# A change to a kernel

A Trainium2 kernel in raw Bass. Each change is traced through the code before it is run; then its result is given, and at the end why.

## The reference

~~~python
import numpy as np
import jax
import jax.numpy as jnp
def _softmax(x, axis=-1):
    return jax.nn.softmax(x, axis=axis)
def _gelu(x):
    return jax.nn.gelu(x, approximate=True)
def _silu(x):
    return jax.nn.silu(x)
def _sigmoid(x):
    return jax.nn.sigmoid(x)
def _layernorm(x, axis=-1, eps=1e-05):
    m = jnp.mean(x, axis=axis, keepdims=True)
    v = jnp.var(x, axis=axis, keepdims=True)
    return (x - m) / jnp.sqrt(v + eps)
def _scatter_add(tgt, idx, src, axis=0):
    return tgt.at[idx].add(src)
def _segment_sum(src, seg, n):
    return jax.ops.segment_sum(src, seg, n)
kernel_name = 'mk_sandwich_d1_jaxref_r4_3dfba7'
def setup_inputs(seed: int=0):
    np.random.seed(seed)
    _w = jnp.asarray
    def _L0_attn_setup():
        import jax, jax.numpy as jnp
        import numpy as np
        import math
        EMBED_DIM = 512
        NUM_HEADS = 16
        HEAD_DIM = EMBED_DIM // NUM_HEADS
        SCALE = 1.0 / math.sqrt(HEAD_DIM)
        _BASE = 2.0 ** (-2.0 ** (-(math.log2(NUM_HEADS) - 3)))
        ALIBI_SLOPES = np.array([_BASE ** i for i in range(1, NUM_HEADS + 1)], dtype=np.float32)
        key = jax.random.key(seed)
        ks = jax.random.split(key, 7)
        B, L, D, R_KV, R_Q = (2, 512, EMBED_DIM, 128, 384)
        std = 0.02
        return {'hidden_states': jax.random.normal(ks[0], (B, L, D), jnp.float32), 'Wq_down': jax.random.normal(ks[1], (R_Q, D), jnp.float32) * std, 'Wq_up': jax.random.normal(ks[2], (NUM_HEADS * HEAD_DIM, R_Q), jnp.float32) * std, 'Wkv_down': jax.random.normal(ks[3], (R_KV, D), jnp.float32) * std, 'k_up': jax.random.normal(ks[4], (NUM_HEADS, R_KV, HEAD_DIM), jnp.float32) * std, 'v_up': jax.random.normal(ks[5], (NUM_HEADS, R_KV, HEAD_DIM), jnp.float32) * std, 'Wo': jax.random.normal(ks[6], (D, D), jnp.float32) * std}
    _L0_attn_in = _L0_attn_setup()
    def _L0_ffn_setup():
        import jax, jax.numpy as jnp
        import numpy as np
        _FP4_LUT = jnp.array([0.0, 0.5, 1.0, 1.5, 2.0, 3.0, 4.0, 6.0, -0.0, -0.5, -1.0, -1.5, -2.0, -3.0, -4.0, -6.0], dtype=jnp.float32)
        GROUP_SIZE = 128
        EPS = 1e-06
        def _dequant_fp4(packed_i32, scales_f16, group_size):
            out_f, in_p = packed_i32.shape
            w = packed_i32.astype(jnp.uint32)
            shifts = jnp.arange(8, dtype=jnp.uint32) * 4
            nib = w[:, :, None] >> shifts & jnp.uint32(15)
            vals = _FP4_LUT[nib.astype(jnp.int32)].reshape(out_f, in_p * 8)
            s = scales_f16.astype(jnp.float32).T
            s_full = jnp.repeat(s, group_size, axis=1)
            return vals * s_full
        key = jax.random.key(seed)
        k1, k2, k3, k4, k5 = jax.random.split(key, 5)
        B, S, H, I = (4, 512, 512, 1408)
        x = jax.random.normal(k1, (B, S, H), dtype=jnp.float32)
        gate_up_packed = jax.random.randint(k2, (2 * I, H // 8), 0, 2147483647, dtype=jnp.int32)
        gate_up_scales = jax.random.uniform(k3, (H // GROUP_SIZE, 2 * I), dtype=jnp.float32).astype(jnp.float16)
        down_packed = jax.random.randint(k4, (H, I // 8), 0, 2147483647, dtype=jnp.int32)
        down_scales = jax.random.uniform(k5, (I // GROUP_SIZE, H), dtype=jnp.float32).astype(jnp.float16)
        return {'x': x, 'gate_up_packed': gate_up_packed, 'gate_up_scales': gate_up_scales, 'down_packed': down_packed, 'down_scales': down_scales}
    _L0_ffn_in = _L0_ffn_setup()
    _d = {'L0_attn_hidden_states': _L0_attn_in['hidden_states'], 'L0_attn_Wq_down': _L0_attn_in['Wq_down'], 'L0_attn_Wq_up': _L0_attn_in['Wq_up'], 'L0_attn_Wkv_down': _L0_attn_in['Wkv_down'], 'L0_attn_k_up': _L0_attn_in['k_up'], 'L0_attn_v_up': _L0_attn_in['v_up'], 'L0_attn_Wo': _L0_attn_in['Wo'], 'L0_ffn_gate_up_packed': _L0_ffn_in['gate_up_packed'], 'L0_ffn_gate_up_scales': _L0_ffn_in['gate_up_scales'], 'L0_ffn_down_packed': _L0_ffn_in['down_packed'], 'L0_ffn_down_scales': _L0_ffn_in['down_scales']}
    _x0 = _d['L0_attn_hidden_states']
    _d['L0_attn_hidden_states'] = jax.random.normal(jax.random.fold_in(jax.random.key(seed), 1), (16, 512, 512), dtype=_x0.dtype)
    del _x0
    return _d
def reference(L0_attn_hidden_states, L0_attn_Wq_down, L0_attn_Wq_up, L0_attn_Wkv_down, L0_attn_k_up, L0_attn_v_up, L0_attn_Wo, L0_ffn_gate_up_packed, L0_ffn_gate_up_scales, L0_ffn_down_packed, L0_ffn_down_scales):
    def _L0_attn_ref(hidden_states, Wq_down, Wq_up, Wkv_down, k_up, v_up, Wo):
        import jax, jax.numpy as jnp
        import numpy as np
        import math
        EMBED_DIM = 512
        NUM_HEADS = 16
        HEAD_DIM = EMBED_DIM // NUM_HEADS
        SCALE = 1.0 / math.sqrt(HEAD_DIM)
        _BASE = 2.0 ** (-2.0 ** (-(math.log2(NUM_HEADS) - 3)))
        ALIBI_SLOPES = np.array([_BASE ** i for i in range(1, NUM_HEADS + 1)], dtype=np.float32)
        B, L, D = hidden_states.shape
        q = hidden_states @ Wq_down.T @ Wq_up.T
        q = q.reshape(B, L, NUM_HEADS, HEAD_DIM).transpose(0, 2, 1, 3)
        c = hidden_states @ Wkv_down.T
        k = jnp.einsum('bsr,hrd->bhsd', c, k_up)
        v = jnp.einsum('bsr,hrd->bhsd', c, v_up)
        scores = jnp.einsum('bhqd,bhkd->bhqk', q, k) * SCALE
        pos = jnp.arange(L)
        dist = jnp.abs(pos[:, None] - pos[None, :]).astype(jnp.float32)
        slopes = jnp.asarray(ALIBI_SLOPES)
        scores = scores - slopes[None, :, None, None] * dist[None, None, :, :]
        causal = pos[:, None] >= pos[None, :]
        scores = jnp.where(causal[None, None], scores, -jnp.inf)
        attn = jax.nn.softmax(scores.astype(jnp.float32), axis=-1).astype(scores.dtype)
        out = jnp.einsum('bhqk,bhkd->bhqd', attn, v)
        out = out.transpose(0, 2, 1, 3).reshape(B, L, D)
        return out @ Wo.T
    def _L0_ffn_ref(x, gate_up_packed, gate_up_scales, down_packed, down_scales):
        import jax, jax.numpy as jnp
        import numpy as np
        _FP4_LUT = jnp.array([0.0, 0.5, 1.0, 1.5, 2.0, 3.0, 4.0, 6.0, -0.0, -0.5, -1.0, -1.5, -2.0, -3.0, -4.0, -6.0], dtype=jnp.float32)
        GROUP_SIZE = 128
        EPS = 1e-06
        def _dequant_fp4(packed_i32, scales_f16, group_size):
            out_f, in_p = packed_i32.shape
            w = packed_i32.astype(jnp.uint32)
            shifts = jnp.arange(8, dtype=jnp.uint32) * 4
            nib = w[:, :, None] >> shifts & jnp.uint32(15)
            vals = _FP4_LUT[nib.astype(jnp.int32)].reshape(out_f, in_p * 8)
            s = scales_f16.astype(jnp.float32).T
            s_full = jnp.repeat(s, group_size, axis=1)
            return vals * s_full
        I = gate_up_packed.shape[0] // 2
        w_gu = _dequant_fp4(gate_up_packed, gate_up_scales, GROUP_SIZE)
        w_down = _dequant_fp4(down_packed, down_scales, GROUP_SIZE)
        gate_up = jnp.einsum('bsh,oh->bso', x, w_gu)
        gate, up = (gate_up[..., :I], gate_up[..., I:])
        h = jax.nn.silu(gate) * up
        y = jnp.einsum('bsi,hi->bsh', h, w_down)
        rms = jnp.sqrt(jnp.mean(y * y, axis=-1, keepdims=True) + EPS)
        return y / rms
    x = L0_attn_hidden_states
    x = x + _layernorm(_L0_attn_ref(_layernorm(x, axis=-1), L0_attn_Wq_down, L0_attn_Wq_up, L0_attn_Wkv_down, L0_attn_k_up, L0_attn_v_up, L0_attn_Wo), axis=-1)
    x = x + _layernorm(_L0_ffn_ref(_layernorm(x, axis=-1), L0_ffn_gate_up_packed, L0_ffn_gate_up_scales, L0_ffn_down_packed, L0_ffn_down_scales), axis=-1)
    return x
_drawn_inputs = setup_inputs
def setup_inputs(seed=0):
    import zlib
    import numpy as np
    out = dict(_drawn_inputs(seed))
    spreads = {}
    factors = {'L0_attn_Wq_down': 4.225, 'L0_attn_Wq_up': 4.171, 'L0_attn_k_up': 4.197}
    for name, (base, spread) in spreads.items():
        noise = np.random.default_rng([zlib.crc32(name.encode()), seed]).standard_normal(out[name].shape)
        drawn = base * np.exp(spread * noise) if base else spread * noise
        out[name] = jnp.asarray(drawn.astype(out[name].dtype))
    for name, factor in factors.items():
        out[name] = (out[name] * factor).astype(out[name].dtype)
    return out
~~~

## The kernel

This version passes the check below. Parts that the changes do not touch are left out, as marked.

~~~python
from contextlib import ExitStack
import concourse.bass as bass
import numpy as np
from concourse import mybir
B, L, D = 16, 512, 512
H, HD = 16, 32
RQ, RKV = 384, 128
I = 1408
P = 128
NT = L // P
KC = D // P
HG = P // HD
NG = H // HG
MI = I // P
GROUPS = D // P
UNITS = 2 * MI + MI
S_X, S_W, S_WQ, S_W4 = 2.0 ** 4, 2.0 ** 8, 2.0 ** 6, 2.0 ** 6
S_C, S_QK, S_V, S_H = 2.0 ** 4, 2.0 ** 4, 2.0 ** 6, 2.0 ** -8
S_SCORE = S_QK * S_QK
ROW_MAX = 1024.0
FP8_SCALE = 2.0 ** 6
EPS, RMS_EPS = 1e-5, 1e-6
COUNTS = {
    "dense": (0, 13, 43, 43), "freev": (0, 9, 31, 31), "freea": (0, 4, 12, 12), "spare": (0, 4, 8, 8),
    "sparefree": (0, 4, 8, 8), "hi": (0, 13, 17, 17),
    "mx": (0, 64, 64, 64), "low": (0, 64, 64, 64), "rowsum": (0, 64, 64, 64), "ln": (0, 2, 2, 2), "mh": (0, 2, 2, 2),
    "mt": (0, 2, 2, 2), "mrowc": (0, 2, 2, 2), "mrow": (0, 96, 96, 96),
    "st": (0, 64, 64, 64), "exp": (0, 64, 64, 64), "pv": (0, 16, 16, 16),
    "oh": (0, 4, 4, 4), "ol": (0, 4, 4, 4), "kstk": (0, 192, 192, 192), "qstk0": (0, 192, 192, 192), "qstk1": (0, 192, 192, 192), "xin": (16, 16, 16, 0),
    "xres": (64, 0, 64, 64), "ln1": (4, 4, 4, 0), "ve": (1, 1, 7, 6), "rs": (1, 1, 7, 6),
    "z2": (0, 0, 4, 4), "add2": (0, 0, 4, 4), "ln3": (0, 0, 4, 4), "yn": (0, 0, 4, 4),
    "po": (0, 0, 4, 4), "out0": (16, 0, 32, 32), "out1": (16, 0, 32, 32), "tanh": (0, 0, 11, 11), "hh": (0, 0, 11, 11),
    "hl": (0, 0, 11, 11), "chain": (8, 16, 48, 40),
}
ATT_JOBS = {"C": 0, "Q": 1, "K": 3, "Q1": 7, "V": 9}
BOTH_JOBS = {"WO": 0, "C": 4, "Q": 5, "K": 7, "Q1": 11, "V": 13, "F": 17, "D": 17 + 2 * MI}
FFN_JOBS = {"WO": 0, "F": 4, "D": 4 + 2 * MI}
TAKES = {"WO": "a", "C": "v", "Q": "v", "K": "v", "Q1": "v", "V": "a", "F": "v", "D": "a"}
HALF = H * NT // 2
AHEAD = 46
SLOTS = ([((2 * s, 2 * s + 1), ()) for s in range(AHEAD // 2)] +
         [((AHEAD + s,), (s,)) for s in range(H * NT - AHEAD)] +
         [((), (H * NT - AHEAD + 2 * s, H * NT - AHEAD + 2 * s + 1)) for s in range(AHEAD // 2)])
NS = len(SLOTS)
LN_SPLIT, LN_ROWS, LN_COPY = (18, 42), (19, 43), (20, 44)
LN1_SLOT = 45
BEHIND = 2
THREE = 18
X_STAGES = 2
V_FIRST = 2
GU_PRODUCTS = 3 * KC
D_PRODUCTS = 3 * MI
D_FIRST = 18
F_FIRST = 30
D_TAIL = 12
PER_SLOT = [8] * (AHEAD // 2) + [5] * (H * NT - AHEAD) + [3.5] * (AHEAD // 2)
LN_AT = (16, 40)
PER_SLOT[17], PER_SLOT[18], PER_SLOT[41] = 11, 10, 11
UP_PRODUCTS = 2 * MI * GU_PRODUCTS
ALL_PRODUCTS = UP_PRODUCTS + NT * D_PRODUCTS
def cut(slot):
    todo = ALL_PRODUCTS - D_TAIL - F_FIRST
    return F_FIRST + int(todo * sum(PER_SLOT[:slot]) / sum(PER_SLOT) + 0.5)
def done(products):
    return next((s for s in range(NS) if cut(s + 1) >= products), NS) if products > F_FIRST else -2
def up_done(m, up):
    return done(GU_PRODUCTS * (2 * m + up + 1))
def down_done(i):
    return done(UP_PRODUCTS + (D_PRODUCTS + D_FIRST, 2 * D_PRODUCTS, 3 * D_PRODUCTS, 4 * D_PRODUCTS)[i])
def layer_program(nc, x, wq_down, wq_up_t, wkv_down_t, k_up_t, v_up_t, wo_t, gu_packed, gu_scales,
                  dn_packed, dn_scales, aug_q, aug_k, tri, eye32, eye16, eye_big, out):
    f32, f16, bf16 = mybir.dt.float32, mybir.dt.float16, mybir.dt.bfloat16
    i32, fp8 = mybir.dt.int32, mybir.dt.float8e4
    ACT, ALU = mybir.ActivationFunctionType, mybir.AluOpType
    ctx = ExitStack()
    with ctx:
        def sb(name, shape, dt):
            return ctx.enter_context(nc.sbuf_tensor(name, shape, dt))
# ... lines 79 to 90 left out
        qst = sb("qst", [P, H, L], f16)
        kst = sb("kst", [P, H, L], f16)
# ... lines 93 to 106 left out
        GUW, DNW = 2 * MI * (D // 8), KC * (I // 8)
        W = GUW + DNW
# ... lines 109 to 117 left out
        raw_wqu = qf[:, 3 * D:6 * D].rearrange("p (a b) -> p a b", a=3)
        raw_kup = qf[:, 6 * D:7 * D]
        raw_vup = qf[:, 7 * D:8 * D]
        raw_wkv = kf[:, 0:D].rearrange("p (a b) -> p a b", a=KC)
        raw_wo = kf[:, D:5 * D].rearrange("p (a b) -> p a b", a=KC)
        SC0, NSC = 5 * W + 4 * D, 2 * MI * GROUPS + KC * MI
        sc16 = arena[:, SC0:SC0 + NSC // 2].bitcast(f16)
        sc32 = arena[:, SC0 + NSC // 2:SC0 + NSC // 2 + NSC]
        mmax = sb("mmax", [P, L], bf16)
        tri_sb = sb("tri_sb", [P, P], f16)
        id32 = sb("id32", [P, P], f32)
        id16 = sb("id16", [P, P], f16)
        idbig = sb("idbig", [P, P], f16)
        ones = sb("ones", [P, HD], f32)
        ncol = sb("ncol", [P, H * NT], f32)
        scol = sb("scol", [P, H * NT], f32)
        lcol = sb("lcol", [P, H * NT], f32)
        mh = sb("mh", [P, 2, 3 * HALF], f16)
        mrow = sb("mrow", [3 * HALF, 2, P], f16)
        half = sb("half", [P, NT], f32)
        st6 = {n: sb("st6_" + n, [P, NT, 6], f32) for n in ("ln1", "ln2", "ln3", "lo")}
        mv = {n: sb("mv_" + n, [P, NT, 2], f32) for n in ("ln1", "ln2", "ln3", "lo")}
        ve = {n: sb("ve_" + n, [P, NT], f32) for n in ("ln1", "ln2", "ln3", "lo")}
        rs = {n: sb("rs_" + n, [P, NT], f32) for n in ("ln1", "ln2", "ln3", "lo")}
        def ps(name):
            return ctx.enter_context(nc.psum_tensor(name, [P, 512], f32))
# ... lines 144 to 149 left out
        probs = (prob, xin, x2t.rearrange("p s a b -> p (s a b)").bitcast(f32).rearrange("p (a b) -> p a b", a=HG))
        def prob_of(s):
            return probs[0 if s % 2 == 0 else 1 if s < X_STAGES else 2]
        def st_bank(e):
            return score[e % 2] if e < THREE else (score + low_bank[1:])[e % 3]
        def mx_bank(k):
            return spare[k % 4] if k < AHEAD else low_bank[k % 2]
        sem = {n: ctx.enter_context(nc.semaphore("s_" + n)) for n in COUNTS}
        s_w = ctx.enter_context(nc.semaphore("s_w"))
        s_w4 = ctx.enter_context(nc.semaphore("s_w4"))
        s_const = ctx.enter_context(nc.semaphore("s_const"))
        s_aug = ctx.enter_context(nc.semaphore("s_aug"))
        s_passed_v = ctx.enter_context(nc.semaphore("s_passed_v"))
        s_passed_t = ctx.enter_context(nc.semaphore("s_passed_t"))
        s_mask = ctx.enter_context(nc.semaphore("s_mask"))
        s_ones = ctx.enter_context(nc.semaphore("s_ones"))
        s_half = ctx.enter_context(nc.semaphore("s_half"))
        s_bits = ctx.enter_context(nc.semaphore("s_bits"))
        s_prep_mm = ctx.enter_context(nc.semaphore("s_prep_mm"))
        s_prep_hi = ctx.enter_context(nc.semaphore("s_prep_hi"))
        s_prep_lo = ctx.enter_context(nc.semaphore("s_prep_lo"))
        s_raw_hi = ctx.enter_context(nc.semaphore("s_raw_hi"))
        s_raw_lo = ctx.enter_context(nc.semaphore("s_raw_lo"))
        s_blk_a = ctx.enter_context(nc.semaphore("s_blk_a"))
        s_blk_v = ctx.enter_context(nc.semaphore("s_blk_v"))
        def val(name, t, k):
            pre, n0, nb, n_last = COUNTS[name]
            if isinstance(t, int) and t == 0:
                return pre + k
            if isinstance(t, int) and t == B:
                return pre + n0 + nb * (B - 2) + n_last + k
            return nb * t + (pre + n0 - nb + k)
        def jobs(t):
            if isinstance(t, int) and t == 0:
                return ATT_JOBS
            return FFN_JOBS if isinstance(t, int) and t == B else BOTH_JOBS
        def job_f(t, m, up):
            return jobs(t)["F"] + 2 * m + up
        def job_q(t, g):
            return jobs(t)["Q"] + g if g < 2 else jobs(t)["Q1"] + g - 2
# ... lines 190 to 212 left out
        def unit_dst(u, s):
            if u < 2 * MI:
                return wgu[:, s, :, P * u:P * u + P]
            return wdn[:, s, u - 2 * MI, :].rearrange("p (a b) -> p a b", a=4)
        block = ctx.enter_context(nc.Block())
        @block.tensor
        def _(pe):
            def open_job(t, n):
# ... lines 221 to 227 left out
                elif not (isinstance(t, int) and t == 0):
                    if n == 3:
                        pe.wait_ge(sem["ol"], val("ol", t, 0))
                    else:
                        taken(pe, t, n - 3)
            def products(dst, tt, first=True, last=True):
                for k, (w, a) in enumerate(tt):
                    ins = nc.tensor.matmul(dst, w, a, start=first and k == 0, stop=last and k == len(tt) - 1)
                return ins
            def transposes(c, src):
                for i in range(NT):
                    ins = nc.tensor.transpose(spare[c][:, P * i:P * i + P], src(i), id32[:, :])
                ins.then_inc(sem["spare"], 1)
            def prepare():
                pe.wait_ge(s_const, 64)
                pe.wait_ge(s_ones, 1)
                pe.wait_ge(s_w, 96)
                for c in range(KC):
                    for r in range(3):
                        ins = nc.tensor.matmul(wide_dense[c][:, :], raw_wqd[:, r, P * c:P * c + P], raw_wqu[:, r, :],
                                               start=r == 0, stop=r == 2)
                    ins.then_inc(s_prep_mm, 1)
                for u in range(UNITS):
                    pe.wait_ge(s_prep_lo, u + 1)
                    pe.wait_ge(s_blk_v if u % 2 else s_blk_a, 4 * (u // 2) + 4)
                    for g in range(4):
                        ins = nc.tensor.transpose(wide_dense[u % 4][:, P * g:P * g + P], wblk[:, u % 4, g, :], id32[:, :])
                    ins.then_inc(s_prep_mm, 1)
                pe.wait_ge(s_prep_lo, KC + UNITS)
                pe.wait_ge(s_raw_lo, 4)
            def step(t, att, ffn, nxt):
                j = jobs(t)
                if att:
                    pe.wait_ge(sem["ln1"], val("ln1", t, 0) if not (isinstance(t, int) and t == 0) else 4)
                    for c in range(KC):
                        transposes(c, lambda i: xin[:, i, P * c:P * c + P])
                if ffn:
                    for part, (lo, hi) in enumerate(((0, 3 * (NG - 1)), (3 * (NG - 1), 3 * NG))):
                        pe.wait_ge(sem["ol"], val("ol", t, part - 1))
                        for i in range(NT):
# ... lines 268 to 272 left out
                            if part == 1:
                                ins.then_inc(sem["dense"], 1)
                if att:
                    pe.wait_ge(sem["sparefree"], val("sparefree", t, 4))
# ... lines 277 to 350 left out
                def lse_rows(part):
                    dst = (psO, low_bank[0])[part]
                    pe.wait_ge(sem["mh"], val("mh", t, part + 1))
                    nc.tensor.transpose(dst[0:3 * HALF, 0:P // 2].bitcast(f16), mh[:, part, :],
                                        id16[:, :]).then_inc(sem["mt"], 1)
                def maximum(k):
                    h, i = k // NT, k % NT
# ... lines 358 to 363 left out
                    nc.tensor.matmul(mx_bank(k)[:, 0:P * (i + 1)], qst[0:P - 3, h, P * i:P * i + P],
                                     kst[0:P - 3, h, 0:P * (i + 1)], start=True, stop=True).then_inc(sem["mx"], 1)
                def transposed(e):
                    s, a = e // HG, e % HG
                    h, kt = HG * (s // NT) + a, s % NT
                    wide = L - P * kt
                    if e == 0 or e == HALF:
                        pe.wait_ge(sem["mrow"], val("mrow", t, 48 if e == 0 else 96))
                    if e == THREE + 2:
                        pe.wait_ge(sem["rowsum"], val("rowsum", t, H * NT))
                    elif e >= 2:
                        pe.wait_ge(sem["exp"], val("exp", t, e - 1 if e < THREE + 2 else e - 2))
                    nc.tensor.matmul(st_bank(e)[:, 0:wide], kst[:, h, P * kt:P * kt + P],
                                     qst[:, h, P * kt:L], start=True, stop=False)
                    nc.tensor.matmul(st_bank(e)[:, 0:P], idbig[:, :], tri_sb[:, :],
                                     start=False, stop=True).then_inc(sem["st"], 1)
                def values(s):
                    g, kt = s // NT, s % NT
                    wide = L - P * kt
                    pe.wait_ge(sem["exp"], val("exp", t, HG * s + HG))
                    if kt == 0 and g > 0:
                        pe.wait_ge(sem["ol"], val("ol", t, g))
                    for a in range(HG):
                        ins = nc.tensor.matmul(psO[HD * a:HD * a + HD, P * kt:L],
                                               v[:, kt, HD * (HG * g + a):HD * (HG * g + a) + HD],
                                               prob_of(s)[:, a, 0:wide], start=kt == 0, stop=kt == NT - 1)
                    ins.then_inc(sem["pv"], 1)
                if not att:
                    for m in range(MI):
# ... lines 393 to 403 left out
                for slot, (low_tiles, exp_tiles) in enumerate(SLOTS):
                    for k in low_tiles:
                        maximum(k)
                    for e in exp_tiles:
                        transposed(e)
                    if ffn:
                        run(cut(slot), cut(slot + 1))
                    for part in range(2):
                        if slot == LN_ROWS[part]:
                            lse_rows(part)
                    for e in exp_tiles:
                        if e % HG == (HG - 1 + BEHIND) % HG and e >= HG - 1 + BEHIND:
                            values((e - BEHIND) // HG)
                values(NG * NT - 1)
                if ffn:
                    run(cut(NS), ALL_PRODUCTS)
            prepare()
            step(0, True, False, True)
            for t in range(1, B):
                step(t, True, True, t < B - 1)
            step(B, False, True, False)
        @block.scalar
        def _(act):
            def prepare():
                act.wait_ge(s_w, 96)
                for n, (dst, src) in enumerate(((kup[:, 0, :], raw_kup), (vup[:, 0, :], raw_vup),
                                                (wkv[:, 0, :, :], raw_wkv), (wo[:, 0, :, :], raw_wo))):
                    nc.scalar.activation(dst, src, ACT.Copy, scale=S_W).then_inc(s_raw_hi, 1)
                def dequantise(u):
                    act.wait_ge(s_bits, 7)
                    if u >= 4:
                        act.wait_ge(s_prep_mm, KC + u - 3)
                    for g in range(4):
                        src, k = block_of(u, g)
                        nc.scalar.activation(wblk[:, u % 4, g, :].rearrange("p (j e) -> p e j", e=2), src, ACT.Copy,
                                             scale=sc32[:, k:k + 1]).then_inc(s_blk_a, 1)
                def high(n, dst, src, scale):
                    act.wait_ge(s_prep_mm, n + 1)
                    nc.scalar.activation(dst, src, ACT.Copy, scale=scale).then_inc(s_prep_hi, 1)
                for c in range(KC):
                    high(c, wq[:, 0, c, :], wide_dense[c][:, :], S_WQ)
                dequantise(0)
                for u in range(UNITS):
                    if u % 2 == 1 and u + 1 < UNITS:
                        dequantise(u + 1)
                    high(KC + u, unit_dst(u, 0), wide_dense[u % 4][:, :].rearrange("p (a b) -> p a b", a=4), 1.0)
            def step(t, att, ffn, nxt):
                j = jobs(t)
                n_spare = [0]
                def high(n, dst, scale):
                    act.wait_ge(sem["dense"], val("dense", t, n + 1))
                    nc.scalar.activation(dst, bank(t, n)[:, :], ACT.Copy, scale=scale).then_inc(sem["hi"], 1)
                def high_spare(c, dst, scale):
                    n_spare[0] += 1
                    act.wait_ge(sem["spare"], val("spare", t, n_spare[0]))
                    nc.scalar.activation(dst, spare[c][:, :], ACT.Copy, scale=scale).then_inc(sem["hi"], 1)
# ... lines 460 to 466 left out
                def o_high(g):
                    act.wait_ge(sem["pv"], val("pv", t, NT * g + NT))
                    nc.scalar.activation(ot[:, 0, g, :], psO[:, :], ACT.Copy).then_inc(sem["oh"], 1)
# ... lines 470 to 478 left out
                def row_copy(part):
                    act.wait_ge(sem["mt"], val("mt", t, part + 1))
                    nc.scalar.activation(mrow[:, part, :], (psO, low_bank[0])[part][0:3 * HALF, 0:P // 2].bitcast(f16), ACT.Copy
                                         ).then_inc(sem["mrowc"], 1)
# ... lines 483 to 526 left out
                for slot, (low_tiles, exp_tiles) in enumerate(SLOTS):
                    for e in exp_tiles:
                        wide = L - P * (e // HG % NT)
                        act.wait_ge(sem["st"], val("st", t, e + 1))
                        nc.scalar.activation(prob_of(e // HG)[:, e % HG, 0:wide], st_bank(e)[:, 0:wide], ACT.Exp,
                                             scale=1.0 / S_SCORE).then_inc(sem["exp"], 1)
                    for k in low_tiles:
                        row_sum(k)
                    for part in range(2):
                        if slot == LN_COPY[part]:
                            row_copy(part)
                    for e in exp_tiles:
                        if e % (HG * NT) == 1 + BEHIND and e > HG * NT:
                            o_high(e // (HG * NT) - 1)
                    if ffn:
                        for m in range(MI):
                            if m and slot == max(0, up_done(m, 0) + 1):
                                tanh(m)
                    for part in range(2):
                        if slot == LN_AT[part]:
                            log_sums(part)
                    if ffn:
# ... lines 549 to 562 left out
        def _(dve):
            chain = [0]
            def link(t, ins):
                chain[0] += 1
                ins.then_inc(sem["chain"], 1)
            def apart():
                dve.sem_inc(s_passed_v, 1)
            def linked(t):
                dve.wait_ge(sem["chain"], chain[0] if t is None else val("chain", t, chain[0]))
            def moments(t, name, src, tiles, ready=None):
                for i in tiles:
                    if ready:
                        ready(i)
                    link(t, nc.vector.bn_stats(st6[name][:, i, :], src(i)))
                linked(t)
                apart()
                for i in tiles:
                    link(t, nc.vector.bn_aggr(mv[name][:, i, :], st6[name][:, i, :]))
                linked(t)
            def normalise(name, dst, src, i):
                return nc.vector.tensor_scalar(dst, src, mv[name][:, i, 0:1], rs[name][:, i:i + 1],
                                               ALU.subtract, ALU.mult)
            def prepare():
                nc.vector.memset(ones[:, :], 1.0).then_inc(s_ones, 1)
                nc.vector.memset(half[:, :], -0.5).then_inc(s_half, 1)
                dve.wait_ge(s_w4, 64)
                def bits(ins):
                    ins.then_inc(s_bits, 1)
                ts = nc.vector.tensor_scalar
                bits(ts(bits1, packed, 0x07070707, 2, ALU.bitwise_and, ALU.logical_shift_left))
                bits(ts(bits2, packed, 0x08080808, 4, ALU.bitwise_and, ALU.logical_shift_left))
                dve.wait_ge(s_bits, 2)
                bits(nc.vector.tensor_tensor(codes[:, 0, :], bits1, bits2, ALU.bitwise_or))
                dve.wait_ge(s_bits, 3)
                bits(ts(bits1, packed, 0x70707070, 2, ALU.bitwise_and, ALU.logical_shift_right))
                bits(ts(bits2, packed, -0x7F7F7F80, None, ALU.bitwise_and))
                dve.wait_ge(s_bits, 5)
                bits(nc.vector.tensor_tensor(codes[:, 1, :], bits1, bits2, ALU.bitwise_or))
                bits(ts(sc32, sc16, FP8_SCALE * S_W4, None, ALU.mult))
                dve.wait_ge(s_bits, 7)
                def low(n, dst, src, scale, hi):
                    dve.wait_ge(s_prep_hi, n + 1)
                    nc.vector.scalar_tensor_tensor(dst, src, scale, hi, ALU.mult, ALU.subtract).then_inc(s_prep_lo, 1)
                def dequantise(u):
                    if u >= 4:
                        dve.wait_ge(s_prep_mm, KC + u - 3)
                    for g in range(4):
                        src, k = block_of(u, g)
                        nc.vector.tensor_scalar(wblk[:, u % 4, g, :].rearrange("p (j e) -> p e j", e=2), src,
                                                sc32[:, k:k + 1], None, ALU.mult).then_inc(s_blk_v, 1)
                for c in range(KC):
                    low(c, wq[:, 1, c, :], wide_dense[c][:, :], S_WQ, wq[:, 0, c, :])
                for n, (dst, src, hi) in enumerate(((kup[:, 1, :], raw_kup, kup[:, 0, :]),
                                                    (vup[:, 1, :], raw_vup, vup[:, 0, :]),
                                                    (wkv[:, 1, :, :].rearrange("p a b -> p (a b)"), kf[:, 0:D],
                                                     wkv[:, 0, :, :].rearrange("p a b -> p (a b)")),
                                                    (wo[:, 1, :, :].rearrange("p a b -> p (a b)"), kf[:, D:5 * D],
                                                     wo[:, 0, :, :].rearrange("p a b -> p (a b)")))):
                    dve.wait_ge(s_raw_hi, n + 1)
                    nc.vector.scalar_tensor_tensor(dst, src, S_W, hi, ALU.mult, ALU.subtract).then_inc(s_raw_lo, 1)
                dequantise(1)
                for u in range(UNITS):
                    if u % 2 == 0 and u + 3 < UNITS:
                        dequantise(u + 3)
                    low(KC + u, unit_dst(u, 1), wide_dense[u % 4][:, :].rearrange("p (a b) -> p a b", a=4), 1.0,
                        unit_dst(u, 0))
                dve.wait_ge(sem["xin"], 16)
                moments(None, "ln1", lambda i: xin[:, i, :], range(NT))
                nc.vector.tensor_scalar(ve["ln1"][:, :], mv["ln1"][:, :, 1], EPS, None, ALU.add).then_inc(sem["ve"], 1)
                dve.wait_ge(sem["rs"], 1)
                for i in range(NT):
                    normalise("ln1", xin[:, i, :], xin[:, i, :], i).then_inc(sem["ln1"], 1)
            def step(t, att, ffn, nxt):
# ... lines 636 to 639 left out
                his = {"P1": 0, "C": 4, "Q": 5, "K": 7, "Q1": 11, "X2": 13 if att else 0}
                def low(kind, i, dst, scale, hi):
                    if kind in ("P1", "X2"):
                        n_spare[0] += 1
# ... lines 644 to 649 left out
                    dve.wait_ge(sem["hi"], val("hi", t, his[kind] + i + 1))
                    nc.vector.scalar_tensor_tensor(dst, src[:, :], scale, hi, ALU.mult, ALU.subtract).then_inc(done, 1)
                def ask_rstd(name):
                    n_ve[0] += 1
# ... lines 654 to 656 left out
                def gate(m):
                    n = job_f(t, m, 0)
                    dve.wait_ge(sem["tanh"], val("tanh", t, m + 1))
                    nc.vector.scalar_tensor_tensor(tb[:, m % 2, :], tb[:, m % 2, :], 1.0, bank(t, n)[:, :],
                                                   ALU.add, ALU.mult).then_inc(sem["freev"], 1)
                def up(m):
                    n = job_f(t, m, 1)
                    dve.wait_ge(sem["dense"], val("dense", t, n + 1))
                    taken(dve, t, job_f(t, m, 0))
                    nc.vector.scalar_tensor_tensor(tb[:, m % 2, :], tb[:, m % 2, :], S_H / (2 * (S_X * S_W4) ** 2),
                                                   bank(t, n)[:, :], ALU.mult, ALU.mult).then_inc(sem["freev"], 1)
                def h_high(m):
                    taken(dve, t, job_f(t, m, 1))
                    if m in (0, 2) and att:
                        name = "qstk0" if m == 0 else "qstk1"
                        dve.wait_ge(sem[name], val(name, t, 192))
                    if m == 8 and att:
                        dve.wait_ge(sem["kstk"], val("kstk", t, 192))
                    nc.vector.tensor_scalar(ht[:, 0, m, :], tb[:, m % 2, :], 1.0, None, ALU.mult).then_inc(sem["hh"], 1)
                def o_low(g):
                    dve.wait_ge(sem["oh"], val("oh", t, g + 1))
                    nc.vector.scalar_tensor_tensor(ot[:, 1, g, :], psO[:, :], 1.0, ot[:, 0, g, :],
                                                   ALU.mult, ALU.subtract).then_inc(sem["ol"], 1)
                def lse_split(part):
                    at = slice(HALF * part, HALF * part + HALF)
                    h1, h2, h3 = (mh[:, part, HALF * n:HALF * n + HALF] for n in range(3))
                    dve.wait_ge(sem["ln"], val("ln", t, part + 1))
                    link(t, nc.vector.tensor_tensor(lcol[:, at], ncol[:, at], lcol[:, at], ALU.subtract))
                    linked(t)
                    link(t, nc.vector.tensor_scalar(h1, lcol[:, at], S_SCORE / ROW_MAX, None, ALU.mult))
                    linked(t)
                    link(t, nc.vector.scalar_tensor_tensor(lcol[:, at], lcol[:, at], S_SCORE / ROW_MAX, h1,
                                                           ALU.mult, ALU.subtract))
                    linked(t)
                    link(t, nc.vector.tensor_scalar(h2, lcol[:, at], 1.0, None, ALU.mult))
                    linked(t)
                    nc.vector.tensor_tensor(h3, lcol[:, at], h2, ALU.subtract).then_inc(sem["mh"], 1)
                def y_moments(i):
                    taken(dve, t, j["D"] + i)
# ... lines 696 to 701 left out
                    n_ve[0] += 1
                    nc.vector.scalar_tensor_tensor(q, var, 1.0 + EPS, q, ALU.mult, ALU.add).then_inc(sem["ve"], 1)
                def y_norm(i):
                    dve.wait_ge(sem["rs"], val("rs", t, n_y[0] + i + 1))
                    normalise("lo", stage[:, i % 2, :], stage[:, i % 2, :], i).then_inc(sem["yn"], 1)
# ... lines 707 to 739 left out
                    for m in range(MI):
                        gate(m)
                        up(m)
                        h_high(m)
                    for i in range(NT):
                        y_moments(i)
                        y_norm(i)
                    return
                if isinstance(t, int) and t == 0:
                    dve.wait_ge(s_mask, 2)
                if ffn:
                    gate(0)
                    up(0)
                for slot, (low_tiles, exp_tiles) in enumerate(SLOTS):
                    for k in low_tiles:
                        wide = P * (k % NT + 1)
                        dve.wait_ge(sem["mx"], val("mx", t, k + 1))
                        apart()
                        nc.vector.tensor_tensor_reduce(out=mx_bank(k)[:, 0:wide], in0=mx_bank(k)[:, 0:wide],
                                                       in1=mmax[:, L - wide:L], scale=-1.0 / S_SCORE, scalar=3e38,
                                                       op0=ALU.add, op1=ALU.min,
                                                       accum_out=ncol[:, k:k + 1]).then_inc(sem["low"], 1)
                    for part in range(2):
                        if slot == LN_SPLIT[part]:
                            lse_split(part)
                    for e in exp_tiles:
                        if e % (HG * NT) == 1 + BEHIND and e > HG * NT:
                            o_low(e // (HG * NT) - 1)
                    if ffn:
                        for m in range(MI):
                            if m and slot == up_done(m, 0) + 2:
                                gate(m)
                            if slot == up_done(m, 1) + 2:
                                if m:
                                    up(m)
                                h_high(m)
# ... lines 776 to 780 left out
                    if nxt and slot == LN1_SLOT:
                        dve.wait_ge(sem["xin"], val("xin", t, 16))
                        moments(t, "ln1", lambda i: xin[:, i, :], range(NT))
                        ask_rstd("ln1")
                        n_ln1 = n_ve[0]
                    if nxt and LN1_SLOT + 2 <= slot < LN1_SLOT + 2 + NT:
                        i = slot - LN1_SLOT - 2
                        dve.wait_ge(sem["rs"], val("rs", t, n_ln1))
                        normalise("ln1", xin[:, i, :], xin[:, i, :], i).then_inc(sem["ln1"], 1)
                o_low(NG - 1)
                if ffn:
                    for i in range(NT):
                        if down_done(i) + 2 >= NS:
                            y_moments(i)
                        if down_done(i) + 3 >= NS:
                            y_norm(i)
            prepare()
            step(0, True, False, True)
            for t in range(1, B):
# ... lines 800 to 802 left out
        def _(pool):
            def power(t, name, k, i0=0, i1=NT):
                pool.wait_ge(sem["ve"], k if t is None else val("ve", t, k))
                nc.gpsimd.tensor_tensor(rs[name][:, i0:i1], ve[name][:, i0:i1], half[:, 0:i1 - i0],
                                        ALU.pow).then_inc(sem["rs"], 1)
            def step(t, att, ffn, nxt):
                k = 0
                if ffn:
                    power(t, "ln2", 1)
                    pool.wait_ge(sem["xres"], val("xres", t, 0))
                    for i in range(NT):
                        pool.wait_ge(sem["z2"], val("z2", t, i + 1))
                        nc.gpsimd.tensor_tensor(x1[:, i, :], x1[:, i, :], z[:, i, :], ALU.add).then_inc(sem["add2"], 1)
                    power(t, "ln3", 2)
                    k = 2
                n_y = (2 if ffn else 0) + (1 if nxt else 0)
                def h_low(m):
                    if m == 0 and att:
                        pool.wait_ge(sem["kstk"], val("kstk", t, 192))
                    pool.wait_ge(sem["hh"], val("hh", t, m + 1))
                    nc.gpsimd.tensor_tensor(ht[:, 1, m, :], tb[:, m % 2, :], ht[:, 0, m, :],
                                            ALU.subtract).then_inc(sem["hl"], 1)
                def y_add(i):
                    pool.wait_ge(sem["yn"], val("yn", t, i + 1))
                    nc.gpsimd.tensor_tensor(stage[:, i % 2, :], stage[:, i % 2, :], x1[:, i, :],
                                            ALU.add).then_inc(sem["po"], 1)
                if not att:
                    for m in range(MI):
                        h_low(m)
                    for i in range(NT):
                        power(t, "lo", n_y + i + 1, i, i + 1)
                        y_add(i)
                    return
                for slot in range(NS):
                    if ffn:
                        for m in range(MI):
                            if slot == up_done(m, 1) + 2:
                                h_low(m)
                        for i in range(NT):
                            if slot == down_done(i) + 3:
                                y_add(i)
                            if slot == down_done(i) + 2:
                                power(t, "lo", n_y + i + 1, i, i + 1)
                    if nxt and slot == LN1_SLOT:
                        power(t, "ln1", n_y)
                if ffn:
                    for i in range(NT):
                        if down_done(i) + 2 >= NS:
                            power(t, "lo", n_y + i + 1, i, i + 1)
                        if down_done(i) + 3 >= NS:
                            y_add(i)
            nc.gpsimd.memset(mmax[:, :], 0.0).then_inc(s_mask, 1)
            pool.wait_ge(s_mask, 1)
            nc.gpsimd.affine_select(out=mmax[:, :], in_=mmax[:, :], compare_op=ALU.is_ge, fill=-1e30, base=L - P,
                                    pattern=[[-1, L]], channel_multiplier=1).then_inc(s_mask, 1)
            pool.wait_ge(s_half, 1)
            power(None, "ln1", 1)
            step(0, True, False, True)
            for t in range(1, B):
                step(t, True, True, t < B - 1)
            step(B, False, True, False)
        @block.sync
        def _(sp):
            rows = lambda a: a.rearrange("(i p) d -> p i d", p=P)
            def step(t, att, ffn, nxt):
                j = jobs(t)
                if att:
                    half_g = NG // 2
                    for last, hi, dst, slots, done, lo_g, hi_g in (
                            (job_q(t, half_g - 1), 0, qst, (0, 1, 0), "qstk0", 0, half_g),
                            (j["K"] + NG - 1, 2, kst, (0, 0, 1), "kstk", 0, NG),
                            (job_q(t, NG - 1), 0, qst, (0, 1, 0), "qstk1", half_g, NG)):
                        taken(sp, t, last)
                        for slot, s in enumerate(slots):
                            for a in range(HG):
                                sp.dma_start(
                                    dst[HD * slot:HD * slot + HD, :, :].rearrange("p (g a) l -> p g a l", a=HG)[:, lo_g:hi_g, a, :],
                                    qk[HD * a:HD * a + HD, hi + s, lo_g:hi_g, :]).then_inc(sem[done], 16)
                    for part in range(2):
                        if part == 1 and nxt:
                            sp.wait_ge(sem["pv"], val("pv", t, X_STAGES))
                            sp.dma_start(xin[:, :, :], rows(x[t + 1, :, :])).then_inc(sem["xin"], 16)
                        sp.wait_ge(sem["mrowc"], val("mrowc", t, part + 1))
                        for n in range(3):
                            sp.dma_start(qst[P - 3 + n:P - 2 + n, H // 2 * part:H // 2 * part + H // 2, :]
                                         .rearrange("p h (i q) -> p (h i) q", q=P),
                                         mrow[HALF * n:HALF * n + HALF, part, :]).then_inc(sem["mrow"], 16)
                if ffn:
                    for i in range(NT):
                        sp.wait_ge(sem["po"], val("po", t, i + 1))
                        sp.dma_start(out[t - 1, P * i:P * i + P, :], stage[:, i % 2, :]).then_inc(sem[f"out{i % 2}"], 16)
                        if att:
                            sp.dma_start(x1[:, i, :], x[t, P * i:P * i + P, :]).then_inc(sem["xres"], 16)
# ... lines 896 to 900 left out
            sp.dma_start(qf[:, 6 * D:8 * D].rearrange("p (a b) -> p a b", a=2)[:, 1, :], v_up_t).then_inc(s_w, 16)
            sp.dma_start(raw_wkv, wkv_down_t.rearrange("(r p) d -> p r d", p=P)).then_inc(s_w, 16)
            sp.dma_start(raw_wo, wo_t.rearrange("(r p) d -> p r d", p=P)).then_inc(s_w, 16)
            for k, (dst, src) in enumerate((
                    (packed[:, 0:GUW].rearrange("p (u w) -> p u w", w=D // 8), gu_packed.rearrange("(u p) w -> p u w", p=P)),
                    (packed[:, GUW:W].rearrange("p (u w) -> p u w", w=I // 8), dn_packed.rearrange("(u p) w -> p u w", p=P)),
                    (sc16[:, 0:2 * MI * GROUPS].rearrange("p (u g) -> p u g", g=GROUPS), gu_scales.rearrange("(u p) g -> p u g", p=P)),
                    (sc16[:, 2 * MI * GROUPS:].rearrange("p (u g) -> p u g", g=MI), dn_scales.rearrange("(u p) g -> p u g", p=P)))):
                sp.dma_start(dst, src).then_inc(s_w4, 16)
            for dst, src in ((tri_sb, tri), (id32, eye32), (id16, eye16), (idbig, eye_big)):
                sp.dma_start(dst[:, :], src).then_inc(s_const, 16)
            sp.dma_start(xin[:, :, :], rows(x[0, :, :])).then_inc(sem["xin"], 16)
            for i in range(NT):
                sp.dma_start(x1[:, i, :], x[0, P * i:P * i + P, :]).then_inc(sem["xres"], 16)
            sp.wait_ge(s_prep_lo, KC)
            sp.wait_ge(s_raw_lo, 4)
            sp.dma_start(qst[96:P - 3, :, :], aug_q[0:HD - 3, :, :]).then_inc(s_aug, 16)
            sp.dma_start(kst[96:P - 3, :, :], aug_k[0:HD - 3, :, :]).then_inc(s_aug, 16)
            for n in range(3):
                sp.dma_start(kst[P - 3 + n:P - 2 + n, :, :], aug_k[HD - 1:HD, :, :]).then_inc(s_aug, 16)
            step(0, True, False, True)
            for t in range(1, B):
# ... lines 923 to 940 left out
    tri = np.where(np.arange(P)[None] < np.arange(P)[:, None], -60000.0, 0.0).astype(np.float16)
# ... lines 942 to 944 left out
def kernel(L0_attn_hidden_states, L0_attn_Wq_down, L0_attn_Wq_up, L0_attn_Wkv_down, L0_attn_k_up, L0_attn_v_up,
# ... lines 946 to 961 left out
    aps = {n: nc.dram_tensor(n, v.shape, mybir.dt.from_np(v.dtype), kind="ExternalInput").ap() for n, v in arrays.items()}
    out = nc.dram_tensor("out", (B, L, D), mybir.dt.float32, kind="ExternalOutput").ap()
# ... lines 964 to 968 left out
~~~

## The check

Each version is built for the chip and then run in the instruction-level simulator with its race detector on. The run must end, and the outputs must be finite and agree with the reference within bounds. A version can fail by a data race, a semaphore race, a deadlock, NaN or inf, wrong values, a read of memory that it has not written, or a refusal by the build. The simulator fills memory that was never written with NaN and refuses most reads of bytes that still belong to an earlier tile. The race detector takes semaphore waits and drains, with what follows from them, as order. Queue order serves between TensorE's matmuls and transposes, except in the row-tile case below; on another engine it does not order a compute instruction's write after an earlier compute instruction's read, whatever the distance. It also counts as data races, when nothing orders them, two engines on one PSUM bank and 32-partition quadrant, reads included; two matmuls from different row tiles of one tiling mode into one bank and quadrant; and two Pool instructions in which different Q7 cores both read or both write the same 16 partitions, the cores being counted from each operand's start partition. A wait on an engine's compute instruction covers its earlier compute instructions. Most reads of SBUF or PSUM bytes last written under another tensor's name are refused, padding included.

## Change 1, to the kernel above

~~~diff
--- before.py
+++ after.py
@@ -25,7 +25,7 @@
     "sparefree": (0, 4, 8, 8), "hi": (0, 13, 17, 17),
     "mx": (0, 64, 64, 64), "low": (0, 64, 64, 64), "rowsum": (0, 64, 64, 64), "ln": (0, 2, 2, 2), "mh": (0, 2, 2, 2),
     "mt": (0, 2, 2, 2), "mrowc": (0, 2, 2, 2), "mrow": (0, 96, 96, 96),
-    "st": (0, 64, 64, 64), "exp": (0, 64, 64, 64), "pv": (0, 16, 16, 16),
+    "st": (0, 64, 64, 64), "exp": (0, 64, 64, 64), "keep": (0, 16, 16, 16), "pv": (0, 16, 16, 16),
     "oh": (0, 4, 4, 4), "ol": (0, 4, 4, 4), "kstk": (0, 192, 192, 192), "qstk0": (0, 192, 192, 192), "qstk1": (0, 192, 192, 192), "xin": (16, 16, 16, 0),
     "xres": (64, 0, 64, 64), "ln1": (4, 4, 4, 0), "ve": (1, 1, 7, 6), "rs": (1, 1, 7, 6),
     "z2": (0, 0, 4, 4), "add2": (0, 0, 4, 4), "ln3": (0, 0, 4, 4), "yn": (0, 0, 4, 4),
@@ -44,7 +44,7 @@
 NS = len(SLOTS)
 LN_SPLIT, LN_ROWS, LN_COPY = (18, 42), (19, 43), (20, 44)
 LN1_SLOT = 45
-BEHIND = 2
+BEHIND = 4
 THREE = 18
 X_STAGES = 2
 V_FIRST = 2
@@ -124,11 +124,9 @@
         sc16 = arena[:, SC0:SC0 + NSC // 2].bitcast(f16)
         sc32 = arena[:, SC0 + NSC // 2:SC0 + NSC // 2 + NSC]
         mmax = sb("mmax", [P, L], bf16)
-        tri_sb = sb("tri_sb", [P, P], f16)
+        keep = sb("keep", [P, P], f32)
         id32 = sb("id32", [P, P], f32)
         id16 = sb("id16", [P, P], f16)
-        idbig = sb("idbig", [P, P], f16)
-        ones = sb("ones", [P, HD], f32)
         ncol = sb("ncol", [P, H * NT], f32)
         scol = sb("scol", [P, H * NT], f32)
         lcol = sb("lcol", [P, H * NT], f32)
@@ -162,7 +160,6 @@
         s_passed_v = ctx.enter_context(nc.semaphore("s_passed_v"))
         s_passed_t = ctx.enter_context(nc.semaphore("s_passed_t"))
         s_mask = ctx.enter_context(nc.semaphore("s_mask"))
-        s_ones = ctx.enter_context(nc.semaphore("s_ones"))
         s_half = ctx.enter_context(nc.semaphore("s_half"))
         s_bits = ctx.enter_context(nc.semaphore("s_bits"))
         s_prep_mm = ctx.enter_context(nc.semaphore("s_prep_mm"))
@@ -239,8 +236,7 @@
                     ins = nc.tensor.transpose(spare[c][:, P * i:P * i + P], src(i), id32[:, :])
                 ins.then_inc(sem["spare"], 1)
             def prepare():
-                pe.wait_ge(s_const, 64)
-                pe.wait_ge(s_ones, 1)
+                pe.wait_ge(s_const, 32)
                 pe.wait_ge(s_w, 96)
                 for c in range(KC):
                     for r in range(3):
@@ -374,13 +370,11 @@
                     elif e >= 2:
                         pe.wait_ge(sem["exp"], val("exp", t, e - 1 if e < THREE + 2 else e - 2))
                     nc.tensor.matmul(st_bank(e)[:, 0:wide], kst[:, h, P * kt:P * kt + P],
-                                     qst[:, h, P * kt:L], start=True, stop=False)
-                    nc.tensor.matmul(st_bank(e)[:, 0:P], idbig[:, :], tri_sb[:, :],
-                                     start=False, stop=True).then_inc(sem["st"], 1)
+                                     qst[:, h, P * kt:L], start=True, stop=True).then_inc(sem["st"], 1)
                 def values(s):
                     g, kt = s // NT, s % NT
                     wide = L - P * kt
-                    pe.wait_ge(sem["exp"], val("exp", t, HG * s + HG))
+                    pe.wait_ge(sem["keep"], val("keep", t, s + 1))
                     if kt == 0 and g > 0:
                         pe.wait_ge(sem["ol"], val("ol", t, g))
                     for a in range(HG):
@@ -412,7 +406,7 @@
                         if slot == LN_ROWS[part]:
                             lse_rows(part)
                     for e in exp_tiles:
-                        if e % HG == (HG - 1 + BEHIND) % HG and e >= HG - 1 + BEHIND:
+                        if e % HG == HG - 1 and e >= HG + BEHIND - 1:
                             values((e - BEHIND) // HG)
                 values(NG * NT - 1)
                 if ffn:
@@ -536,7 +530,7 @@
                         if slot == LN_COPY[part]:
                             row_copy(part)
                     for e in exp_tiles:
-                        if e % (HG * NT) == 1 + BEHIND and e > HG * NT:
+                        if e % (HG * NT) == HG + 1 and e > HG * NT:
                             o_high(e // (HG * NT) - 1)
                     if ffn:
                         for m in range(MI):
@@ -583,7 +577,6 @@
                 return nc.vector.tensor_scalar(dst, src, mv[name][:, i, 0:1], rs[name][:, i:i + 1],
                                                ALU.subtract, ALU.mult)
             def prepare():
-                nc.vector.memset(ones[:, :], 1.0).then_inc(s_ones, 1)
                 nc.vector.memset(half[:, :], -0.5).then_inc(s_half, 1)
                 dve.wait_ge(s_w4, 64)
                 def bits(ins):
@@ -673,6 +666,11 @@
                     if m == 8 and att:
                         dve.wait_ge(sem["kstk"], val("kstk", t, 192))
                     nc.vector.tensor_scalar(ht[:, 0, m, :], tb[:, m % 2, :], 1.0, None, ALU.mult).then_inc(sem["hh"], 1)
+                def keep_causal(s):
+                    dve.wait_ge(sem["exp"], val("exp", t, HG * s + HG))
+                    diagonal = prob_of(s)[:, :, 0:P]
+                    nc.vector.tensor_tensor(diagonal, diagonal, keep[:, :].unsqueeze(1).broadcast_to([P, HG, P]),
+                                            ALU.min).then_inc(sem["keep"], 1)
                 def o_low(g):
                     dve.wait_ge(sem["oh"], val("oh", t, g + 1))
                     nc.vector.scalar_tensor_tensor(ot[:, 1, g, :], psO[:, :], 1.0, ot[:, 0, g, :],
@@ -746,7 +744,7 @@
                         y_norm(i)
                     return
                 if isinstance(t, int) and t == 0:
-                    dve.wait_ge(s_mask, 2)
+                    dve.wait_ge(s_mask, 4)
                 if ffn:
                     gate(0)
                     up(0)
@@ -763,7 +761,9 @@
                         if slot == LN_SPLIT[part]:
                             lse_split(part)
                     for e in exp_tiles:
-                        if e % (HG * NT) == 1 + BEHIND and e > HG * NT:
+                        if e % HG == 1 and e > 1:
+                            keep_causal(e // HG - 1)
+                        if e % (HG * NT) == HG + 1 and e > HG * NT:
                             o_low(e // (HG * NT) - 1)
                     if ffn:
                         for m in range(MI):
@@ -787,6 +787,7 @@
                         i = slot - LN1_SLOT - 2
                         dve.wait_ge(sem["rs"], val("rs", t, n_ln1))
                         normalise("ln1", xin[:, i, :], xin[:, i, :], i).then_inc(sem["ln1"], 1)
+                keep_causal(NG * NT - 1)
                 o_low(NG - 1)
                 if ffn:
                     for i in range(NT):
@@ -855,6 +856,10 @@
             pool.wait_ge(s_mask, 1)
             nc.gpsimd.affine_select(out=mmax[:, :], in_=mmax[:, :], compare_op=ALU.is_ge, fill=-1e30, base=L - P,
                                     pattern=[[-1, L]], channel_multiplier=1).then_inc(s_mask, 1)
+            nc.gpsimd.memset(keep[:, :], 3e38).then_inc(s_mask, 1)
+            pool.wait_ge(s_mask, 3)
+            nc.gpsimd.affine_select(out=keep[:, :], in_=keep[:, :], compare_op=ALU.is_ge, fill=0.0, base=0,
+                                    pattern=[[1, P]], channel_multiplier=-1).then_inc(s_mask, 1)
             pool.wait_ge(s_half, 1)
             power(None, "ln1", 1)
             step(0, True, False, True)
@@ -907,7 +912,7 @@
                     (sc16[:, 0:2 * MI * GROUPS].rearrange("p (u g) -> p u g", g=GROUPS), gu_scales.rearrange("(u p) g -> p u g", p=P)),
                     (sc16[:, 2 * MI * GROUPS:].rearrange("p (u g) -> p u g", g=MI), dn_scales.rearrange("(u p) g -> p u g", p=P)))):
                 sp.dma_start(dst, src).then_inc(s_w4, 16)
-            for dst, src in ((tri_sb, tri), (id32, eye32), (id16, eye16), (idbig, eye_big)):
+            for dst, src in ((id32, eye32), (id16, eye16)):
                 sp.dma_start(dst[:, :], src).then_inc(s_const, 16)
             sp.dma_start(xin[:, :, :], rows(x[0, :, :])).then_inc(sem["xin"], 16)
             for i in range(NT):
~~~

### Trace

1. The diff, in order.
- `COUNTS` gains `"keep"`, 16 per step.
- `BEHIND` goes from 2 to 4.
- `tri_sb`, `idbig` and `ones` go; `keep` [P, P] f32 comes.
- `s_ones` goes; PE `prepare` waits `s_const` 32 instead of 64.
- `transposed` loses the mask matmul; the first matmul closes the group and increments `st`.
- `values(s)` waits `keep` instead of `exp`; its trigger becomes `e % HG == HG - 1`.
- `o_high` and `o_low` trigger at `e % 16 == 5`.
- DVE gains `keep_causal(s)`: `min` on the diagonal blocks of `prob_of(s)`, in place.
- DVE waits `s_mask` 4; Pool builds `keep`; sync loads two constants.

2. Space and constants. Freed: 256 (`tri_sb`) + 256 (`idbig`) + 128 (`ones`) = 640 bytes per partition. Added: 512. SBUF shrinks. One semaphore goes and one comes. `s_const` receives two DMAs of 16, so 32 is the full count. The printed code has no other reader of the removed names; left-out lines are not judged.

3. Who writes `keep`? Pool: memset 3e38 (third `s_mask` increment), wait 3, `affine_select` (fourth). Could wait 3 be met without the memset? Pool has issued exactly three increments by then, so all are needed. Both instructions start at partition 0, so each Q7 core keeps its own 16 partitions. DVE waits for 4, the total, before the slot loop at t = 0.

4. Is the mask the right way round? The predicate is 0 + j - p >= 0, else 0.0. The prob tile has key on partitions (stationary `kst`) and query on the free axis. It keeps query >= key, as `tri` did with `arange[None] < arange[:, None]` masked. Only the first P columns straddle the diagonal, since the tile begins at query P*kt. The mask covers `[:, :, 0:P]` for all four heads.

5. Counts. `keep_causal(e // HG - 1)` at e = 5, 9, ..., 61 gives s = 0..14, and the call after the loop gives 15: 16 increments. `val("keep", t, s+1)` is s+1 at t = 0 and 16t + s + 1 later. Step B has no attention. The `exp` wait is 4s+4; at e = 5, s = 0 it is 4, from tiles 0..3.

6. Values schedule. e >= 7 and e % 4 == 3: e = 7 gives s = 0, e = 11 gives 1, e = 35 gives 7, e = 63 gives 14, and `values(15)` follows. All 16 are issued once, in order.

7. Is a prob buffer overwritten too early? s = 0 and s = 2 share `prob`. Exp 8 waits `st` 9, from `transposed(8)`. Single tiles e = 0..17 sit in slots 23..40, pairs (18,19), (20,21), (22,23) from slot 41. Tile 4n+3 always ends a slot and 4n+4 starts the next, so `values(0)` is issued before `transposed(8)`. Matmuls complete in program order, as the Trainium skill's TensorE page says, so `st` 9 implies `values(0)` done, and that one waited for `keep`. For s = 3 and 5 in `x2t`, exp 20 follows `values(3)` at e = 19. The same chain orders DVE's in-place write against the next exp.

8. `xin`, used by s = 1: the DMA of the next x waits `pv` 2. `values(1)` waited `keep` 2, so DVE's write is before the DMA. First `x2t` use is e = 12, slot 35. `PER_SLOT` sums to 367, and 234 of 354 scheduled products finish the up projection near weight 243: 189 through slot 22, then 5 per slot, so slot 33. The PE's reads of `x2t` precede `st` 13, assuming the omitted `run` follows `cut`. At the step's end PE has run `values(15)` before any next-step transpose that frees rewriting of `x2t`.

9. Deadlock? PE's `values(3)` at e = 19 (slot 41) waits `keep` 4, given at e = 17 (slot 40). ACT at e = 21 (slot 42) runs exp 20, 21, then `o_high(0)` on `pv` 4, already issued. DVE in slot 42 does `lse_split(1)` (ln from slot 40), `keep_causal(4)` on `exp` 20, then `o_low(0)`. PE's `values(4)` at e = 23 (slot 43) waits `ol` 1 from slot 42. `lse_rows(1)` in slot 43 needs `mh` 2 from slot 42. At e = 37 and 53 the pattern repeats with `values(7)` and `values(11)` at 35 and 51. At the end, `values(14)` needs `keep` 15 from e = 61; `keep_causal(15)` precedes `o_low(3)` and needs only `exp` 64. No cycle.

10. Banks. The removed matmul wrote the same score bank; `transposed` keeps its `exp` or `rowsum` waits. `keep_causal` touches SBUF only. `start=True` starts the group afresh. psO is read by ACT, then DVE, before `ol`. No collision is added.

11. Operand legality. The DVE `tensor_tensor` has two fp32 SBUF inputs, both from partition 0, so the different-quadrant hang does not apply. The broadcast is a step 0 on a free dimension. In place, same pattern, the second operand elsewhere: sound.

12. Magnitude. Without the -60000, masked logits keep the linear ALiBi term, if the omitted augmentation is linear; the need for `mmax` in the first pass agrees. Head 0 has slope 0.707, so key 127 against query 0 adds 89.8, above fp32's exp limit of about 88.7; with scores of spread near 1.3 some entries overflow to inf. Does it reach the output? `min(inf, 0.0)` is 0.0, unlike a product. Kept entries are at most about 1 and pass under 3e38. Maxima and row sums use the `mmax`-masked scores, not these. PE reads only after `keep`. So inf lives only in prob between exp and min. The Trainium skill does not say whether a stored inf is an error. The check asks for finite outputs, yet option E names inf on the way, so a residual risk remains.

13. Weighing. Ordering, counts, buffer reuse and mask direction close. The riskiest new access is DVE's in-place write to the diagonal blocks, closed by `pe.wait_ge(sem["keep"], val("keep", t, s + 1))` together with the `exp` wait. The one open point is the transient inf, which `ALU.min` removes. The forecast is a pass, with E the most likely alternative.

Verdict before the run: it passes the check (chance of passing: 70 in 100).

### Result

The version produced NaN or inf.

~~~text
NonfiniteError: dt.float32@score0_set:[[512, 128], [1, 512]]_acted has 6 nonfinite elements, 0.0091552734375%
~~~

## Trying a fix

Step 12 found it: the 6 nonfinite elements are 6 of 128 × 512 in `score0_set`'s `_acted` result, the `ACT.Exp` output before `ALU.min`. Exponents must shrink before `exp`; `lse_split` already forms their row term, and `o_high` and `o_low` can scale back exactly.

~~~diff
--- before.py
+++ after.py
@@ -46,4 +46,6 @@
 LN1_SLOT = 45
 BEHIND = 4
+P_DOWN = 2.0 ** 48
+P_SHIFT = float(np.log(P_DOWN))
 THREE = 18
 X_STAGES = 2
@@ -461,5 +463,5 @@
                 def o_high(g):
                     act.wait_ge(sem["pv"], val("pv", t, NT * g + NT))
-                    nc.scalar.activation(ot[:, 0, g, :], psO[:, :], ACT.Copy).then_inc(sem["oh"], 1)
+                    nc.scalar.activation(ot[:, 0, g, :], psO[:, :], ACT.Copy, scale=P_DOWN).then_inc(sem["oh"], 1)
                 def row_sum(k):
                     wide = P * (k % NT + 1)
@@ -674,5 +676,5 @@
                 def o_low(g):
                     dve.wait_ge(sem["oh"], val("oh", t, g + 1))
-                    nc.vector.scalar_tensor_tensor(ot[:, 1, g, :], psO[:, :], 1.0, ot[:, 0, g, :],
+                    nc.vector.scalar_tensor_tensor(ot[:, 1, g, :], psO[:, :], P_DOWN, ot[:, 0, g, :],
                                                    ALU.mult, ALU.subtract).then_inc(sem["ol"], 1)
                 def lse_split(part):
@@ -680,5 +682,6 @@
                     h1, h2, h3 = (mh[:, part, HALF * n:HALF * n + HALF] for n in range(3))
                     dve.wait_ge(sem["ln"], val("ln", t, part + 1))
-                    link(t, nc.vector.tensor_tensor(lcol[:, at], ncol[:, at], lcol[:, at], ALU.subtract))
+                    link(t, nc.vector.scalar_tensor_tensor(lcol[:, at], ncol[:, at], -P_SHIFT, lcol[:, at],
+                                                           ALU.add, ALU.subtract))
                     linked(t)
                     link(t, nc.vector.tensor_scalar(h1, lcol[:, at], S_SCORE / ROW_MAX, None, ALU.mult))
~~~

The row term falls by 48 ln 2, about 33.3, so a masked exponent may reach about 122 before `exp` overflows, against an ALiBi part of 89.8. Kept probabilities shrink by 2^48, far above fp32's floor for every weight that matters, and both printed readers of the value sums multiply it back. No count, wait or buffer changes. Left are an unseen reader of `psO`, a left-out narrower dtype, and a race hidden behind the first failure. Chance of passing: 84 in 100.

The patched version passed the check.

The run confirms that no `exp` result overflowed on these inputs and that the scaled-back sums agree with the reference; nothing was run on a chip. The patch cures the overflow and keeps the mask matmul out. It gives up 48 binades at the small end of the kept probabilities. The margin depends on the inputs: about 122 less 89.8 leaves 32 for score differences. The two scale edits and the shift were tested only together.

## Why change 1 failed

The deciding rule comes from the check and the message: an inf in an activation's result fails, even if a later instruction overwrites it.

Before the change, the `idbig`/`tri_sb` matmul added the mask product to the score bank ahead of `st`, so `ACT.Exp` did not see a bare future logit. `keep_causal` waits for `exp` and so comes too late for that rule.

Likely only the checker objects: `ALU.min` with 0.0 turns +inf into 0.0 before TensorE reads it. No chip was run.

The trace in hindsight. Step 12 computed 89.8 against 88.7, then misjudged it. It asked "Does it reach the output?" and let "`min(inf, 0.0)` is 0.0" settle the matter, although the step itself notes that "a residual risk remains", and the check lists NaN or inf as a failure of its own. Step 13 then called it "the one open point" and ranked it below a pass.

Step 12's "scores of spread near 1.3" was given no derivation. If the left-out lines that build `aug_q` and `aug_k` keep the bias linear for future keys, the slope arithmetic alone puts head 0's entries at distance 126 (89.1) and 127 (89.8) over the limit, before the score difference and the row's log-sum are counted, in each of 16 batches.

Step 11 called both inputs fp32, but `prob`'s declaration is left out.

The recounts in steps 5 to 9 hold: 16 `keep` increments, a `PER_SLOT` sum of 367, and the slot numbers for e = 17, 19 and 21. The patched version leaves all of them as they were, and it passes.

To carry over. When a causal mask moves from before exp to after it, compute the largest unmasked exponent per head, here slope times 127 plus the score difference, against fp32's limit of about 88.7. Count an inf in the intermediate as a failure where the check covers values on the way, even if a later `min` removes it.
